# A change to a kernel

A Trainium2 kernel in raw Bass. Each change is traced through the code before it is run; then its result is given, and at the end why.

## The inputs

From the reference program:

~~~python
kernel_name = 'mk_decoder_preln_d1_seqx_r8_9a05ab'
~~~

The reference program's inputs, by name, type and shape:

~~~text
x: float32 [4, 256, 256]
ctx_512: float32 [4, 256, 64]
L0_attn_Wq: float32 [256, 1024]
L0_attn_Wk: float32 [256, 2048]
L0_attn_Wv: float32 [256, 2048]
L0_attn_Wb: float32 [256, 16]
L0_attn_Wa: float32 [256, 8]
L0_attn_A_log: float32 [8]
L0_attn_dt_bias: float32 [8]
L0_attn_conv_q_w: float32 [1024, 1, 4]
L0_attn_conv_k_w: float32 [2048, 1, 4]
L0_attn_conv_v_w: float32 [2048, 1, 4]
L0_attn_Wg: float32 [256, 1024]
L0_attn_norm_w: float32 [128]
L0_attn_Wo: float32 [1024, 256]
L0_xattn_Wq: float32 [64, 64]
L0_xattn_Wk: float32 [64, 64]
L0_xattn_gamma_raw: float32 []
L0_ffn_gate_w: float32 [8, 256]
L0_ffn_base_gate_up: float32 [256, 1408]
L0_ffn_base_down: float32 [704, 256]
L0_ffn_expert_gate_up: float32 [8, 256, 1408]
L0_ffn_expert_down: float32 [8, 704, 256]
~~~

## The kernel

This version passes the check below. Parts that the changes do not touch are left out, as marked.

~~~python
from contextlib import ExitStack
import numpy as np
import concourse.bass as bass
from concourse import mybir
F32 = mybir.dt.float32
ALU = mybir.AluOpType
ACT = mybir.ActivationFunctionType
P = 128
BATCH, SEQ, HID = 4, 256, 256
T = BATCH * SEQ
KT_H = HID // P
TT_N = T // P
HEADS, DH = 8, 128
STEPS = 64
CH = SEQ // STEPS
MU = 2 * STEPS
BC = BATCH * CH
NB = 32
BLOCKS = MU // NB
HALF = NB // 2
CONV = 4
EPS = 1e-5
CTX = 64
TOPK = int(SEQ * 0.3)
ROUNDS = -(-TOPK // 8)
LN_EXP = "natural_log_exp_and_others"
K_PROJ = 10
EXPERTS = 8
JOBS = 2 * T // P + EXPERTS - 1
SLOT_TILES = JOBS + JOBS % 2
def mask_table():
    j = np.arange(P)[:, None]
    i = np.arange(P)[None, :]
    out = {"ident": (i == j), "ones": np.ones((P, P)), "strict": (i > j)}
    t = np.arange(P)[:, None]
    out["cum"] = (t <= i // 2) & (t < STEPS)
    out["rest"] = (t > i // 2) & (t < STEPS)
    out["even"] = i == 2 * t
    out["odd"] = i == 2 * t + 1
    tt = np.arange(STEPS)[None, :]
    out["upto"] = t <= tt
    out["seen"] = t // 2 <= tt
    c = np.zeros((P, 16))
    c[:, 3] = EPS
    c[:, 4] = 1.0
    c[:, 5] = -0.5
# ... lines 47 to 50 left out
    out["filled"] = np.broadcast_to(P * np.arange(TT_N), (P, TT_N))
    return {k: v.astype(np.float32) for k, v in out.items()}
MASKS = mask_table()
MASK_AT = {}
# ... lines 55 to 58 left out
MASK_W = _at
def some(v):
    return not isinstance(v, int) or v > 0
class Head:
    def __init__(self, h, par, use):
        self.h, self.par, self.use = h, par, use
def run_heads(step):
    head = lambda h: Head(h, h % 2, h // 2) if 0 <= h < HEADS else None
    for s in range(HEADS + 3):
        step(head(s), head(s - 1), head(s - 2), head(s - 3))
def b_items():
    out = [("gram", b) for b in range(BATCH)]
    for b in range(BATCH):
        out += [("qk", b), ("vtok", b)]
    for kind in LEVEL_KINDS:
        if kind == "t64":
            out += [("kend", b) for b in range(BATCH)]
        out += [(kind, u) for u in range(2)]
    return out
LEVEL_KINDS = ("p32", "t32", "x32", "p64", "t64")
ITEMS = b_items()
B_ITEMS = len(ITEMS)
AT = {item: i for i, item in enumerate(ITEMS)}
QK_END = AT["qk", BATCH - 1] + 1
V_END = AT["vtok", BATCH - 1] + 1
PRE = 3 * BATCH
PER_HEAD = {k: sum(1 for kind, _ in ITEMS if kind == k) for k in dict(ITEMS)}
LEVEL_SLOT = {8: ("p32",), 9: ("t32",), 10: ("x32",), 11: ("p64",)}
def attention(nc, ctx, t, dram):
    sb, sem = t["sb"], t["sem"]
    masks = sb("masks", [P, MASK_W])
    def mask(name, rows=P):
        at, n = MASK_AT[name]
        return masks[0:rows, at:at + n]
    ident, ones = mask("ident"), mask("ones")
    eps, one = (mask("scal")[:, i:i + 1] for i in (3, 4))
    minus_half, half = (mask("scal")[:, i:i + 1] for i in (5, 6))
# ... lines 96 to 102 left out
    rows = sb("rows", [STEPS, 2, HEADS])
    eA = sb("eA", [STEPS, HEADS])
    g_sb = sb("g_sb", [STEPS, HEADS, BC])
    beta_sb = sb("beta_sb", [STEPS, 2, HEADS, BC])
    scal = sb("scal", [P, HEADS, 4, BC])
    cw = sb("cw", [P, HEADS, 5, CONV])
    normw = sb("normw", [P, 1])
    wbuf = [sb(f"wbuf{i}", [P, KT_H, 5, DH]) for i in range(2)]
    wo = [sb(f"wo{i}", [P, HID]) for i in range(2)]
    wg = [sb(f"wg{i}", [P, KT_H, DH]) for i in range(2)]
    cwh = [sb(f"cwh{i}", [P, 5, CONV]) for i in range(2)]
    sh = [sb(f"sh{i}", [P, 4, BC]) for i in range(2)]
    kT = [sb(f"kT{i}", [P, BATCH, CH, MU]) for i in range(2)]
    qE = [sb(f"qE{i}", [P, BATCH, CH, STEPS]) for i in range(2)]
    vtok = [sb(f"vtok{i}", [P, BATCH, CH, DH]) for i in range(2)]
    mq = [sb(f"mq{i}", [P, BATCH, CH, STEPS]) for i in range(2)]
    gate = [sb(f"gate{i}", [P, T]) for i in range(2)]
    y = [sb(f"y{i}", [P, 2, SEQ]) for i in range(2)]
    kraw = sb("kraw", [P, 2 * T])
    qraw = sb("qraw", [P, T])
    vraw = sb("vraw", [P, 2 * T])
    ksum = sb("ksum", [P, BC])
    kn = sb("kn", [P, BC])
    beta_n = sb("beta_n", [P, BC])
    minus_beta = sb("minus_beta", [P, BC])
    qn = sb("qn", [P, HEADS, TT_N])
    factor = sb("factor", [P, TT_N])
    kend = sb("kend", [P, BATCH, CH, DH])
    osq = sb("osq", [P, T])
    sq = [osq[:, i * 512:(i + 1) * 512] for i in range(2)]
    gm = sb("gm", [STEPS, BC, STEPS])
    dx = sb("dx", [P, BC, STEPS])
    ex = sb("ex", [P, BC, STEPS])
    dm = sb("dm", [P, BC, STEPS])
    aT = sb("aT", [P, BATCH, CH, MU])
    TT = [sb(f"TT{i}", [P, BATCH, CH, MU]) for i in range(2)]
    X1 = sb("X1", [P, BC, STEPS])
    P32 = sb("P32", [P, BC, NB])
    XP = sb("XP", [P, BC, STEPS])
    blk = sb("blk", [P, NB, NB])
    inv = sb("inv", [P, HALF, NB])
    term = sb("term", [P, 136])
    a_blocks = nc.dram_tensor("a_blocks", (BC * BLOCKS * NB * NB,), F32, kind="Internal").ap()
    inverses = nc.dram_tensor("inverses", (BC * BLOCKS * NB * NB,), F32, kind="Internal").ap()
    R = sb("R", [P, BATCH, DH])
    U = R
    S = sb("S", [P, BATCH, DH])
    oT = sb("oT", [P, BATCH, SEQ])
    og = oT[:, :, :].rearrange("p b t -> p (b t)")
    bankA, bankB, bankC = t["banks"][0:2], t["banks"][2:6], t["banks"][6:8]
    zs = vraw[0:STEPS, 0:BC * 24].rearrange("p (n c) -> p n c", c=24)
    zt = vraw[0:STEPS, 512:512 + 768].rearrange("p (i n) -> p i n", i=3)
# ... lines 155 to 185 left out
    sp_step = sem("sp_step")
    g_done = sem("g_done")
    beta_done = sem("beta_done")
    scal_mm = sem("scal_mm")
    scal_done = sem("scal_done")
    pre_free = sem("pre_free")
    w_in0 = sem("w_in0")
    w_in1 = sem("w_in1")
    wo_in0 = sem("wo_in0")
    wo_in1 = sem("wo_in1")
    cwh_done = sem("cwh_done")
    sh_done = sem("sh_done")
    proj_done = sem("proj_done")
    gate_mm = sem("gate_mm")
    evac_done = sem("evac_done")
    conv_step = sem("conv_step")
    silu_done = sem("silu_done")
    gate_done = sem("gate_done")
    gm_done = sem("gm_done")
    dmat_done = sem("dmat_done")
    dexp_done = sem("dexp_done")
    dm_done = sem("dm_done")
    sq_done = sem("sq_done")
    norm_mm = sem("norm_mm")
    sums_done = sem("sums_done")
    beta_step = sem("beta_step")
    kn_done = sem("kn_done")
    osums_done = sem("osums_done")
    factor_done = sem("factor_done")
    qe_done = sem("qe_done")
    b_mm = sem("b_mm")
    at_done = sem("at_done")
    qk_used = sem("qk_used")
    kend_done = sem("kend_done")
    vtok_done = sem("vtok_done")
    p32_done = sem("p32_done")
    t32_done = sem("t32_done")
    x32_done = sem("x32_done")
    p64_done = sem("p64_done")
    tt_done = sem("tt_done")
    tt_zero = sem("tt_zero")
    zeros_done = sem("zeros_done")
    a_out = sem("a_out")
    blk_in = sem("blk_in")
    inv_step = sem("inv_step")
    inv_done = sem("inv_done")
    inv_out = sem("inv_out")
    x1_done = sem("x1_done")
    tt_in = sem("tt_in")
    ks_mm = sem("ks_mm")
    r_done = sem("r_done")
    u_mm = sem("u_mm")
    u_done = sem("u_done")
# ... lines 239 to 251 left out
    wo_in = [wo_in0, wo_in1]
    raised = {"pe": [o_mm, oss_mm, u_mm, wo_mm], "dve": [acc_done, og_step], "act": [osq_done]}
    def raise_once(eng, who):
        for n in raised[who]:
            eng.sem_inc(n, 1)
    left = {"gram": at_done, "qk": qk_used, "kend": kend_done, "vtok": vtok_done, "p32": p32_done, "t32": t32_done, "x32": x32_done, "p64": p64_done, "t64": tt_done}
    def a_free(pe, kind, i, h):
        if kind == "decay":
            if i < 2:
                if some(h):
                    pe.wait_ge(sums_done, 6 * h - 1 + i)
            else:
                pe.wait_ge(dexp_done, 4 * h + i - 1)
        elif kind == "proj":
            if i < 2:
                pe.wait_ge(dexp_done, 4 * h + 3 + i)
            elif i < 7:
                pe.wait_ge(conv_step, 30 * h + 3 * i - 3)
            else:
                pe.wait_ge(conv_step, 30 * h + 3 * i)
        elif kind == "norm":
            if i == 0:
                pe.wait_ge(conv_step, 30 * h + 18)
            elif i < 4:
                pe.wait_ge(sums_done, 6 * h + i)
            elif some(h):
                pe.wait_ge(gate_done, 2 * h - 5 + i)
            elif i == 4:
                pe.wait_ge(conv_step, 30 * h + 30)
            else:
                pe.wait_ge(sums_done, 6 * h + 4)
        elif isinstance(h, int) and h == HEADS - 1:
            pe.wait_ge(sums_done, 6 * HEADS - 1 + i)
        elif i == 0:
            pe.wait_ge(conv_step, 30 * (h + 1) + 30)
        else:
            pe.wait_ge(sums_done, 6 * (h + 1) + 4)
    proj_bank = lambda p: p % 2 if p < 6 else 0
    norm_bank = lambda i: 1 if i < 4 else i % 2
    def b_free(pe, idx, h):
        if idx >= 4:
            kind, k = ITEMS[idx - 4]
            pe.wait_ge(left[kind], PER_HEAD[kind] * h + k + 1)
        elif not isinstance(h, int) or h > 0:
            kind, k = ITEMS[idx - 4 + B_ITEMS]
            pe.wait_ge(left[kind], PER_HEAD[kind] * (h - 1) + k + 1)
    def sync_program(sp):
        sp.dma_start(ctok.rearrange("p (n d) -> p n d", d=CTX),
                     dram["ctx"].rearrange("b s d -> (b s) d").rearrange("(n p) d -> p n d", p=P)).then_inc(ctx_in, 16)
# ... lines 301 to 322 left out
        def gather(B):
            sp.wait_ge(at_done, 4 * B.h + 4)
            for q in range(BLOCKS):
                rows_ = slice(q * NB, (q + 1) * NB)
                sp.dma_start(diag[q], aT[rows_, :, :, rows_].rearrange("p b c n -> p (b c) n")).then_inc(a_out, 16)
            sp.wait_ge(a_out, 16 * BLOCKS * (B.h + 1))
            for k in range(2):
                sp.dma_start(blk[k * STEPS:(k + 1) * STEPS, :, :].rearrange("p r i -> p (r i)"), blocks).then_inc(blk_in, 16)
        def scatter(B):
            sp.wait_ge(inv_done, B.h + 1)
            for k in range(2):
                sp.dma_start(solved[k], inv[k * STEPS:(k + 1) * STEPS, :, :]).then_inc(inv_out, 16)
            sp.wait_ge(inv_out, 32 * (B.h + 1))
            sp.wait_ge(tt_zero, B.h + 1)
            for q in range(BLOCKS):
                rows_ = slice(q * NB, (q + 1) * NB)
                sp.dma_start(TT[B.par][rows_, :, :, rows_].rearrange("p b c n -> p (b c) n"), back[q]).then_inc(tt_in, 16)
        def step(A, B, C, E):
            if B:
                gather(B)
            if A:
# ... lines 344 to 348 left out
                for i, (w, j) in enumerate((("Wq", 0), ("Wk", 0), ("Wk", 1), ("Wv", 0), ("Wv", 1))):
                    src = dram[w].rearrange("(k p) (j h n) -> p k j h n", p=P, n=DH, h=HEADS)[:, :, j, A.h, :]
                    sp.dma_start(wbuf[A.par][:, :, i, :], src).then_inc(w_in[A.par], 16)
            if B:
                scatter(B)
                if B.h >= 2:
                    sp.wait_ge(wo_mm, 4 * (B.h - 1) + 1)
                sp.dma_start(wg[B.par][:, :, :], dram["Wg"].rearrange("(k p) (h n) -> h p k n", p=P, n=DH)[B.h]).then_inc(wo_in[B.par], 16)
                sp.dma_start(wo[B.par][:, :], dram["Wo"].rearrange("(h p) n -> h p n", p=P)[B.h]).then_inc(wo_in[B.par], 16)
            if B and B.h == 0:
# ... lines 359 to 362 left out
    PROJ = [1, 2, 0, 3, 4]
    def context_products(pe):
        mm = nc.tensor.matmul
        pe.wait_ge(ctx_in, 48)
        for i in range(11):
            bank = bankC[i % 2]
            if some(i - 1):
                pe.wait_ge(ctx_used, i - 1)
            if i < 2:
                for k in range(4):
                    last = nc.tensor.transpose(bank[0:CTX, k * P:(k + 1) * P], ctok[:, (4 * i + k) * CTX:(4 * i + k + 1) * CTX], ident)
            elif i == 2:
                for k in range(2):
                    last = nc.tensor.transpose(bank[0:CTX, k * CTX:(k + 1) * CTX], wqk[:, k * CTX:(k + 1) * CTX], ident[0:CTX, 0:CTX])
            elif i < 7:
                pe.wait_ge(ctx_used, 3)
                w, half = (i - 3) // 2, (i - 3) % 2
                last = mm(bank[0:CTX, :], wqkT[:, w * CTX:(w + 1) * CTX], hT[:, half * 512:(half + 1) * 512], start=True, stop=True)
            else:
                pe.wait_ge(ctx_used, 7)
                for k in range(2):
                    n = 2 * (i - 7) + k
                    last = mm(bank[:, k * SEQ:(k + 1) * SEQ], qcT[:, n * P:(n + 1) * P],
                              kcT[:, n // 2 * SEQ:(n // 2 + 1) * SEQ], start=True, stop=True)
            last.then_inc(ctx_mm, 1)
    def context_copies(act):
        dst = [hT[:, 0:512], hT[:, 512:T], wqkT, qcT[:, 0:512], qcT[:, 512:T], kcT[:, 0:512], kcT[:, 512:T]] \
            + [simout[:, i * 512:(i + 1) * 512] for i in range(4)]
        for i, d in enumerate(dst):
            act.wait_ge(ctx_mm, i + 1)
            rows_, cols = d.shape[0], d.shape[1]
            nc.scalar.activation(d, bankC[i % 2][0:rows_, 0:cols], ACT.Copy).then_inc(ctx_used, 1)
    def tensor_program(pe):
        mm = nc.tensor.matmul
        raise_once(pe, "pe")
        pe.wait_ge(masks_in, 16)
# ... lines 399 to 407 left out
        for bc in range(BC):
            for kt in range(KT_H):
                last = mm(bankA[0][0:STEPS, bc * 24:(bc + 1) * 24], xnT[:, kt, bc * STEPS:(bc + 1) * STEPS], wab[:, kt, :],
                          start=kt == 0, stop=kt == 1)
        last.then_inc(z_mm, 1)
        pe.wait_ge(g_done, 1)
        pe.wait_ge(beta_done, 1)
        gf = g_sb[:, :, :].rearrange("p h n -> p (h n)")
        for i, m in enumerate(("cum", "rest", "ones")):
            mm(bankA[1][:, i * P:(i + 1) * P], mask(m, STEPS), gf, start=True, stop=True)
        for i, m in enumerate(("even", "odd")):
            last = mm(bankA[1][:, 3 * P:4 * P], mask(m, STEPS), beta_sb[:, i, :, :].rearrange("p h n -> p (h n)"),
                      start=i == 0, stop=i == 1)
        last.then_inc(scal_mm, 1)
        pe.wait_ge(scal_done, 4)
        def proj(A, p):
            wblk = PROJ[p // 2]
            if p == 0:
                pe.wait_ge(w_in[A.par], 5 * 16 * (A.use + 1))
            a_free(pe, "proj", p, A.h)
            for kt in range(KT_H):
                last = mm(bankA[proj_bank(p)][:, :], wbuf[A.par][:, kt, wblk, :], xnT[:, kt, (p % 2) * 512:(p % 2 + 1) * 512],
                          start=kt == 0, stop=kt == 1)
            last.then_inc(proj_done, 1)
        def gates(B):
            pe.wait_ge(wo_in[B.par], 32 * (B.use + 1))
            for i in range(2):
                a_free(pe, "gate", i, B.h)
                for kt in range(KT_H):
                    last = mm(bankA[i][:, :], wg[B.par][:, kt, :], xnT[:, kt, i * 512:(i + 1) * 512], start=kt == 0, stop=kt == 1)
                last.then_inc(gate_mm, 1)
        def decays(A, these):
            pe.wait_ge(gm_done, A.h + 1)
            for i in these:
                a_free(pe, "decay", i, A.h)
                mm(bankA[i % 2][:, :], mask("rest" if i < 2 else "ones", STEPS),
                   gm[:, (i % 2) * 8:(i % 2 + 1) * 8, :].rearrange("p n t -> p (n t)"),
                   start=True, stop=True).then_inc(dmat_done, 1)
        def norm(A, i):
            pe.wait_ge(sq_done, 6 * A.h + i + 1)
            a_free(pe, "norm", i, A.h)
            for c in range(4):
                last = mm(bankA[norm_bank(i)][:, c:c + 1], sq[i % 2][:, c * P:(c + 1) * P], ones[:, 0:1], start=True, stop=True)
            last.then_inc(norm_mm, 1)
        def b_item(idx, B):
            kind, n = ITEMS[idx]
            h, par, bank = B.h, B.par, bankB[(B_ITEMS * B.h + idx) % 4]
            b_free(pe, idx, h)
            if kind in ("gram", "qk", "vtok", "kend"):
                b = n
                if kind != "kend" and b == 0:
                    pe.wait_ge(silu_done, 10 * h + 10)
                if kind == "kend" and b == 0:
                    pe.wait_ge(kt_copied, 4 * h + 4)
                for c in range(CH):
                    out = bank[:, c * P:(c + 1) * P]
                    kc = kraw[:, (b * CH + c) * MU:(b * CH + c + 1) * MU]
                    if kind == "gram":
                        last = mm(out, kc, kc, start=True, stop=True)
                    elif kind == "qk":
                        at = (b * CH + c) * STEPS
                        last = mm(bank[:, c * STEPS:(c + 1) * STEPS], kc, qraw[:, at:at + STEPS], start=True, stop=True)
                    elif kind == "kend":
                        last = nc.tensor.transpose(out, kT[par][:, b, c, :], ident)
                    else:
                        at = (b * CH + c) * MU
                        last = nc.tensor.transpose(out, vraw[:, at:at + MU], ident)
                last.then_inc(b_mm, 1)
                return
            if kind == "p32":
                pe.wait_ge(at_done, 4 * h + 2 * n + 2)
                pe.wait_ge(x1_done, 2 * h + 2)
            elif kind == "t32":
                pe.wait_ge(p32_done, 2 * h + n + 1)
            elif kind == "x32":
                pe.wait_ge(t32_done, 2 * h + n + 1)
            elif kind == "p64":
                pe.wait_ge(x32_done, 2 * h + n + 1)
            else:
                pe.wait_ge(p64_done, 2 * h + n + 1)
            for k in range(BC // 2):
                m = n * (BC // 2) + k
                a_m, t_m = aT[:, m // CH, m % CH, :], TT[par][:, m // CH, m % CH, :]
                cols = slice(k * STEPS, (k + 1) * STEPS)
                if kind == "p32":
                    last = mm(bank[:, cols], a_m, X1[:, m, :], start=True, stop=True)
                elif kind == "t32":
                    last = mm(bank[0:32, cols], P32[:, m, :], t_m.rearrange("p (g s c) -> p g s c", s=2, c=32)[:, :, 1, :], start=True, stop=True)
                elif kind == "x32":
                    last = nc.tensor.transpose(bank[0:64, cols], t_m[0:64, 0:64], ident[0:64, 0:64])
                elif kind == "p64":
                    last = mm(bank[64:128, cols], a_m[0:64, 64:128], XP[0:64, m, :], start=True, stop=True)
                else:
                    last = mm(bank[0:64, cols], XP[64:128, m, :], t_m[64:128, 64:128], start=True, stop=True)
            last.then_inc(b_mm, 1)
        def scan(C, slot):
            c, ph = slot // 3, slot % 3
            h, par = C.h, C.par
            if ph == 0 and c > 0:
                for b in range(BATCH):
                    if some(12 * h + 4 * c):
                        pe.wait_ge(s_done, 12 * h + 4 * c)
                    last = mm(bankC[0][:, b * P:(b + 1) * P], kT[par][:, b, c, :], S[:, b, :], start=True, stop=True)
                last.then_inc(ks_mm, 1)
            if ph == 1:
                if c > 0:
                    if some(4 * h + c):
                        pe.wait_ge(o_done, 4 * h + c)
                elif not isinstance(h, int) or h > 0:
                    if some(4 * h):
                        pe.wait_ge(acc_done, 4 * h + 1)
                if c == 0:
                    pe.wait_ge(tt_done, 2 * h + 2)
                for b in range(BATCH):
                    if c > 0:
                        pe.wait_ge(r_done, 12 * h + 4 * (c - 1) + b + 1)
                    last = mm(bankC[1][:, b * P:(b + 1) * P], TT[par][:, b, c, :], R[:, b, :] if c else vtok[par][:, b, c, :],
                              start=True, stop=True)
                last.then_inc(u_mm, 1)
            if ph == 2:
                pe.wait_ge(u_done, 4 * h + c + 1)
                if c == 0:
                    pe.wait_ge(qe_done, 2 * h + 2)
                for b in range(BATCH):
                    out = bankC[1][:, b * STEPS:(b + 1) * STEPS]
                    if c > 0:
                        mm(out, S[:, b, :], qE[par][:, b, c, :], start=True, stop=False)
                    last = mm(out, U[:, b, :], mq[par][:, b, c, :], start=c == 0, stop=True)
                last.then_inc(o_mm, 1)
                if c < CH - 1:
                    for b in range(BATCH):
                        last = mm(bankC[0][:, b * P:(b + 1) * P], kend[:, b, c, :], U[:, b, :], start=True, stop=True)
                    last.then_inc(s_mm, 1)
        def out_sums(C):
            pe.wait_ge(o_done, 4 * C.h + 4)
            pe.wait_ge(osq_done, C.h + 2)
            for n in range(TT_N):
                last = mm(bankC[0][:, n:n + 1], osq[:, n * P:(n + 1) * P], ones[:, 0:1], start=True, stop=True)
            last.then_inc(oss_mm, 1)
        def out_proj(C):
            pe.wait_ge(og_step, C.h + 2)
            pe.wait_ge(osums_done, C.h + 1)
            for n in range(4):
                if n >= 2:
                    if some(4 * C.h + n - 1):
                        pe.wait_ge(acc_done, 4 * C.h + n)
                for k in range(2):
                    tile = 2 * n + k
                    last = mm(bankC[n % 2][:, k * HID:(k + 1) * HID], og[:, tile * P:(tile + 1) * P], wo[C.par][:, :],
                              start=True, stop=True)
                last.then_inc(wo_mm, 1)
        def step(A, B, C, E):
            if B:
                for idx in range(PRE):
                    b_item(idx, B)
            if E:
                out_sums(E)
            if A:
                decays(A, (0, 1))
            if E:
                out_proj(E)
            for slot in range(12):
# ... lines 570 to 587 left out
    def scalar_program(act):
# ... lines 589 to 603 left out
        n1, n2 = BC * HEADS, BC * HEADS * 2
        a(zs[:, :, :], bankA[0][0:STEPS, 0:BC * 24].rearrange("p (n c) -> p n c", c=24), ACT.Copy).then_inc(sp_step, 1)
        act.wait_ge(sp_step, 3)
        a(zt[:, 1, 0:n1], zt[:, 1, 0:n1], ACT.Exp).then_inc(sp_step, 1)
# ... lines 608 to 611 left out
        act.wait_ge(scal_mm, 1)
        v = bankA[1][:, :].rearrange("p (i h n) -> p i h n", i=4, h=HEADS)
        for i, f in enumerate((ACT.Exp, ACT.Exp, ACT.Exp, ACT.Copy)):
            a(scal[:, :, i, :], v[:, i, :, :], f).then_inc(scal_done, 1)
        def evac(A, p):
            act.wait_ge(proj_done, K_PROJ * A.h + p + 1)
            if some(10 * A.h + p - 1):
                act.wait_ge(silu_done, 10 * A.h + p - 1)
            if p == 0:
                act.wait_ge(cwh_done, A.h + 1)
            cb = PROJ[p // 2]
            a(y[p % 2][:, :, :].rearrange("p b t -> p (b t)"), bankA[proj_bank(p)][:, :], ACT.Copy,
              scale=cwh[A.par][:, cb, 3:4]).then_inc(evac_done, 1)
        def silu(A, p):
# ... lines 626 to 631 left out
            if p == 4 and some(A.h):
                act.wait_ge(qe_done, 2 * A.h)
            if p == 6 and (not isinstance(A.h, int) or A.h > 0):
                if some(B_ITEMS * (A.h - 1) + V_END):
                    act.wait_ge(b_mm, B_ITEMS * (A.h - 1) + V_END)
# ... lines 637 to 642 left out
        def gates(B):
            if isinstance(B.h, int) and B.h == 0:
                act.wait_ge(slots_zeroed, 16 * SLOT_TILES)
            for i in range(2):
                if some(2 * B.h + 1 + i):
                    act.wait_ge(gate_mm, 2 * B.h + 1 + i)
                if not isinstance(B.h, int) or B.h >= 2:
                    act.wait_ge(og_step, B.h)
                a(gate[B.par][:, i * 512:(i + 1) * 512], bankA[i][:, :], ACT.Silu).then_inc(gate_done, 1)
        def decays(A, these):
            nc.scalar.preload_act_table_set(LN_EXP)
            for i in these:
                act.wait_ge(dmat_done, 4 * A.h + i + 1)
                if i == 0:
                    if some(4 * A.h):
                        act.wait_ge(at_done, 4 * A.h)
                if i == 2:
                    if some(2 * A.h):
                        act.wait_ge(qe_done, 2 * A.h)
                dst = (dx if i < 2 else ex)[:, (i % 2) * 8:(i % 2 + 1) * 8, :]
                a(dst.rearrange("p n t -> p (n t)"), bankA[i % 2][:, :], ACT.Exp).then_inc(dexp_done, 1)
        def square(A, i):
            if i >= 2:
                act.wait_ge(norm_mm, 6 * A.h + i - 1)
            if i == 0 and (not isinstance(A.h, int) or A.h >= 2):
                act.wait_ge(oss_mm, A.h - 1)
            act.wait_ge(silu_done, 10 * A.h + (4 if i < 4 else 6))
            src = kraw[:, i * 512:(i + 1) * 512] if i < 4 else qraw[:, (i - 4) * 512:(i - 3) * 512]
            a(sq[i % 2], src, ACT.Square).then_inc(sq_done, 1)
        def out_square(C, head):
            act.wait_ge(o_done, 4 * C.h + 4)
            act.wait_ge(oss_mm, C.h + 1)
            act.wait_ge(norm_mm, 6 * head + 6)
            a(osq[:, :], oT[:, :, :].rearrange("p b t -> p (b t)"), ACT.Square).then_inc(osq_done, 1)
        def keep_k(B):
            for b in range(BATCH):
                if b == 0:
                    act.wait_ge(silu_done, 10 * B.h + 10)
                if b == 0 and (not isinstance(B.h, int) or B.h >= 2):
                    act.wait_ge(ks_mm, 3 * (B.h - 1))
                    act.wait_ge(b_mm, B_ITEMS * (B.h - 1))
                a(kT[B.par][:, b, :, :].rearrange("p c n -> p (c n)"), kraw[:, b * 512:(b + 1) * 512], ACT.Copy).then_inc(kt_copied, 1)
        def copy_b(idx, B):
            kind, n = ITEMS[idx]
            if kind not in ("vtok", "p32", "t32", "x32", "p64", "t64"):
                return
            act.wait_ge(b_mm, B_ITEMS * B.h + idx + 1)
            bank = bankB[(B_ITEMS * B.h + idx) % 4]
            if kind == "vtok":
                b = n
# ... lines 693 to 696 left out
                for c in range(CH):
                    last = a(vtok[B.par][:, b, c, :], bank[:, c * P:(c + 1) * P], ACT.Copy, scale=kn[:, b * CH + c:b * CH + c + 1])
                last.then_inc(vtok_done, 1)
                return
            ms = slice(n * (BC // 2), (n + 1) * (BC // 2))
            full = bank[:, :].rearrange("p (m c) -> p m c", c=STEPS)
            tt = TT[B.par][:, :, :, :].rearrange("p b c n -> p (b c) n")
            if kind == "p32":
# ... lines 705 to 717 left out
        def scan(C, slot):
            c, ph = slot // 3, slot % 3
            if ph == 2:
                act.wait_ge(o_mm, 4 * C.h + c + 2)
                if c == 0:
                    act.wait_ge(og_step, C.h + 1)
                    act.wait_ge(osq_done, C.h + 1)
                a(oT[:, :, c * STEPS:(c + 1) * STEPS], bankC[1][:, 0:BATCH * STEPS].rearrange("p (b t) -> p b t", b=BATCH),
                  ACT.Copy).then_inc(o_done, 1)
        def step(A, B, C, E):
# ... lines 728 to 757 left out
    def vector_program(dve):
# ... lines 759 to 776 left out
        dve.wait_ge(sp_step, 7)
        v.scalar_tensor_tensor(out=zt[:, 0, 0:n1], in0=zt[:, 0, 0:n1], scalar=0.0, in1=zt[:, 1, 0:n1], op0=ALU.max,
                               op1=ALU.add).then_inc(sp_step, 1)
        dve.wait_ge(sp_step, 8)
# ... lines 781 to 790 left out
        def conv(A, p):
            dve.wait_ge(evac_done, 10 * A.h + p + 1)
            cb = PROJ[p // 2]
            src = bankA[proj_bank(p)][:, :].rearrange("p (b t) -> p b t", b=2)
            for k in range(1, CONV):
                if k > 1:
                    topk(A, 2 * p + k - 2)
                    if some(30 * A.h + 3 * p + k - 1):
                        dve.wait_ge(conv_step, 30 * A.h + 3 * p + k - 1)
                if k < 3:
                    if some(2 * ROUNDS * A.h + 2 * p + k - 1):
                        dve.wait_ge(topk_step, 2 * ROUNDS * A.h + 2 * p + k - 1)
                if k == 1 and p == 0:
                    dve.wait_ge(sim_in[A.par], 16 * (A.use + 1))
                v.scalar_tensor_tensor(out=y[p % 2][:, :, k:], in0=src[:, :, 0:SEQ - k], scalar=cwh[A.par][:, cb, 3 - k:4 - k],
                                       in1=y[p % 2][:, :, k:], op0=ALU.mult, op1=ALU.add).then_inc(conv_step, 1)
        def topk(A, k):
            w = simw[A.par][:, :]
            if k == 2 * ROUNDS - 1:
                at = (TOPK - 1) % 8
                ins = v.tensor_copy(thr[:, A.h:A.h + 1], m8[:, at:at + 1])
            elif k % 2 == 0:
                ins = v.max(out=m8[:, :], in_=w)
            else:
                ins = v.match_replace(out=w, in_to_replace=m8[:, :], in_values=w, imm_value=-3.0e38)
            ins.then_inc(topk_step, 1)
        def norm_sum(A, i):
            dve.wait_ge(norm_mm, 6 * A.h + i + 1)
            bank = bankA[norm_bank(i)][:, 0:4]
            if i < 4:
                if i == 0 and some(A.h):
                    dve.wait_ge(kn_done, A.h)
                v.tensor_scalar(ksum[:, 4 * i:4 * i + 4], bank, 1e-24, None, ALU.max).then_inc(sums_done, 1)
            else:
                v.tensor_scalar(qn[:, :, (i - 4) * 4:(i - 3) * 4][:, A.h, :], bank, 1e-24, DH * EPS, ALU.max, ALU.mult).then_inc(sums_done, 1)
        def fold_beta(A):
            if some(A.h):
                dve.wait_ge(dm_done, 2 * A.h)
                dve.wait_ge(sh_done, A.h)
            dve.wait_ge(sums_done, 6 * A.h + 4)
            v.reciprocal(beta_n[:, :], ksum[:, :]).then_inc(beta_step, 1)
            dve.wait_ge(beta_step, 3 * A.h + 1)
            v.scalar_tensor_tensor(out=minus_beta[:, :], in0=beta_n[:, :], scalar=-1.0, in1=scal[:, :, 3, :][:, A.h, :], op0=ALU.mult,
                                   op1=ALU.mult).then_inc(beta_step, 1)
            dve.wait_ge(beta_step, 3 * A.h + 2)
            v.tensor_tensor(beta_n[:, :], beta_n[:, :], scal[:, :, 3, :][:, A.h, :], ALU.mult).then_inc(beta_step, 1)
        def evac_b(idx, B):
            kind, n = ITEMS[idx]
            b = n
            if kind not in ("gram", "qk", "kend"):
                return
            dve.wait_ge(b_mm, B_ITEMS * B.h + idx + 1)
            bank = bankB[(B_ITEMS * B.h + idx) % 4][:, :]
            if kind == "gram":
                if b == 0:
                    dve.wait_ge(dm_done, 2 * B.h + 2)
                v.tensor_tensor(aT[:, b, :, :].rearrange("p c (t j) -> p (c t) j", j=2), bank.rearrange("p (t j) -> p t j", j=2),
                                dx[:, b * CH:(b + 1) * CH, :].rearrange("p c (n a) -> p (c n) a", a=1).to_broadcast([P, CH * STEPS, 2]),
                                ALU.mult).then_inc(at_done, 1)
            elif kind == "qk":
                if b == 0 and (not isinstance(B.h, int) or B.h >= 2):
                    if some(4 * (B.h - 1)):
                        dve.wait_ge(o_mm, 4 * (B.h - 1) + 1)
                v.tensor_tensor(mq[B.par][:, b, :, :].rearrange("p c n -> p (c n)"), bank[:, 0:CH * STEPS],
                                dm[:, b * CH:(b + 1) * CH, :].rearrange("p c n -> p (c n)"), ALU.mult).then_inc(qk_used, 1)
            else:
                if b == 0:
                    dve.wait_ge(sh_done, B.h + 1)
                v.tensor_tensor(kend[:, b, :, :], bank.rearrange("p (c n) -> p c n", c=CH),
                                sh[B.par][:, 1, b * CH:(b + 1) * CH].rearrange("p (c a) -> p c a", a=1).to_broadcast([P, CH, DH]),
                                ALU.mult).then_inc(kend_done, 1)
        def turn_blocks(B):
            dve.wait_ge(tt_in, 16 * BLOCKS * (B.h + 1))
            if B.h == 0:
                dve.wait_ge(zeros_done, 1)
            else:
                dve.wait_ge(b_mm, B_ITEMS * (B.h - 1) + AT["p32", 1] + 1)
            tt = TT[B.par][:, :, :, :].rearrange("p b c n -> p (b c) n")
            for g in range(2):
                rows_ = slice(2 * g * NB, (2 * g + 1) * NB)
                v.transpose(X1[rows_, :, g * NB:(g + 1) * NB], tt[rows_, :, rows_]).then_inc(x1_done, 1)
        def scan(C, slot):
            c, ph = slot // 3, slot % 3
            h, par = C.h, C.par
            if ph == 0 and c > 0:
                if some(3 * h + c):
                    dve.wait_ge(ks_mm, 3 * h + c)
                for b in range(BATCH):
                    v.scalar_tensor_tensor(out=R[:, b, :], in0=bankC[0][:, b * P:(b + 1) * P],
                                           scalar=sh[par][:, 0, b * CH + c:b * CH + c + 1], in1=vtok[par][:, b, c, :],
                                           op0=ALU.mult, op1=ALU.add).then_inc(r_done, 1)
            if ph == 1:
                dve.wait_ge(u_mm, 4 * h + c + 2)
                if c == 0:
                    if some(4 * h):
                        dve.wait_ge(o_mm, 4 * h + 1)
                v.tensor_tensor(U[:, :, :], bankC[1][:, :].rearrange("p (b n) -> p b n", b=BATCH),
                                sh[par][:, 3, :].rearrange("p (b c a) -> p b c a", b=BATCH, a=1)[:, :, c, :].to_broadcast([P, BATCH, DH]),
                                ALU.mult).then_inc(u_done, 1)
            if ph == 2 and c < CH - 1:
                dve.wait_ge(s_mm, 3 * h + c + 1)
                for b in range(BATCH):
                    if c == 0:
                        v.tensor_copy(S[:, b, :], bankC[0][:, b * P:(b + 1) * P]).then_inc(s_done, 1)
                    else:
                        v.scalar_tensor_tensor(out=S[:, b, :], in0=S[:, b, :], scalar=sh[par][:, 2, b * CH + c:b * CH + c + 1],
                                               in1=bankC[0][:, b * P:(b + 1) * P], op0=ALU.mult, op1=ALU.add).then_inc(s_done, 1)
        def out_gate(C):
            dve.wait_ge(osq_done, C.h + 2)
            v.scalar_tensor_tensor(out=og[:, :], in0=oT[:, :, :].rearrange("p b t -> p (b t)"), scalar=normw[:, 0:1],
                                   in1=gate[C.par][:, :], op0=ALU.mult, op1=ALU.mult).then_inc(og_step, 1)
        def out_rms(E):
            dve.wait_ge(oss_mm, E.h + 2)
            v.scalar_tensor_tensor(out=factor[:, :], in0=bankC[0][:, 0:TT_N], scalar=1.0 / DH, in1=qn[:, E.h, :],
                                   op0=ALU.mult, op1=ALU.add).then_inc(osums_done, 1)
        def out_add(E):
            dve.wait_ge(factor_done, E.h + 1)
            for n in range(4):
                dve.wait_ge(wo_mm, 4 * E.h + n + 2)
                for k in range(2):
                    tile = 2 * n + k
                    last = v.scalar_tensor_tensor(out=acc[:, tile, :], in0=bankC[n % 2][:, k * HID:(k + 1) * HID],
                                                  scalar=factor[:, tile:tile + 1], in1=acc[:, tile, :], op0=ALU.mult, op1=ALU.add)
                last.then_inc(acc_done, 1)
        def step(A, B, C, E):
            if B:
                for idx in range(PRE):
                    evac_b(idx, B)
            if E:
                out_rms(E)
                out_add(E)
            for slot in range(12):
                if B:
                    if slot == 7:
                        turn_blocks(B)
                if C:
                    scan(C, slot)
                if A and slot < 10:
# ... lines 929 to 939 left out
    def gpsimd_program(pool):
# ... lines 941 to 946 left out
        pool.wait_ge(scal_done, 4)
        g.tensor_scalar(scal[:, :, 0, :], scal[:, :, 0, :], -1.0, None, ALU.mult).then_inc(scal_done, 1)
        pool.wait_ge(scal_done, 5)
        def start(A):
            h = A.h
            if not isinstance(h, int) or h >= 2:
                if some(30 * (h - 1)):
                    pool.wait_ge(conv_step, 30 * (h - 1))
            g.tensor_copy(cwh[A.par][:, :, :].rearrange("p a k -> p (a k)"),
                          cw[:, :, :, :].rearrange("p h a k -> p h (a k)")[:, h, :]).then_inc(cwh_done, 1)
            if some(4 * h):
                pool.wait_ge(dmat_done, 4 * h)
            g.tensor_tensor(gm[:, :, :], g_sb[:, h, :].rearrange("p (n a) -> p n a", a=1).to_broadcast([STEPS, BC, STEPS]),
                            mask("upto", STEPS).rearrange("p (a n) -> p a n", a=1).to_broadcast([STEPS, BC, STEPS]),
                            ALU.mult).then_inc(gm_done, 1)
        def norm(A):
            pool.wait_ge(sums_done, 6 * A.h + 4)
            if some(4 * A.h):
                pool.wait_ge(vtok_done, 4 * A.h)
            g.tensor_tensor(kn[:, :], ksum[:, :], half.to_broadcast([P, BC]), ALU.pow).then_inc(kn_done, 1)
        def out_rms(E):
            pool.wait_ge(osums_done, E.h + 1)
            g.tensor_tensor(factor[:, :], factor[:, :], minus_half.to_broadcast([P, TT_N]), ALU.pow).then_inc(factor_done, 1)
        def decays(A):
            h = A.h
            pool.wait_ge(dexp_done, 4 * h + 2)
            if some(4 * h):
                pool.wait_ge(qk_used, 4 * h)
            g.tensor_tensor(dm[:, :, :], dx[:, :, :], mask("seen").rearrange("p (a n) -> p a n", a=1).to_broadcast([P, BC, STEPS]),
                            ALU.mult).then_inc(dm_done, 1)
        def fold_beta(A):
            h = A.h
            pool.wait_ge(dm_done, 2 * h + 1)
            pool.wait_ge(beta_step, 3 * h + 3)
            g.tensor_tensor(dx[:, :, :], dx[:, :, :], minus_beta[:, :].rearrange("p (n a) -> p n a", a=1).to_broadcast([P, BC, STEPS]),
                            ALU.mult).then_inc(dm_done, 1)
        def scalars(A):
            h = A.h
            if not isinstance(h, int) or h >= 2:
                pool.wait_ge(r_done, 12 * (h - 1))
                pool.wait_ge(u_done, 4 * (h - 1))
                pool.wait_ge(s_done, 12 * (h - 1))
            g.tensor_copy(sh[A.par][:, 0:3, :].rearrange("p a k -> p (a k)"),
                          scal[:, :, 0:3, :].rearrange("p h a k -> p h (a k)")[:, h, :])
            g.tensor_copy(sh[A.par][:, 3, :], beta_n[:, :]).then_inc(sh_done, 1)
        def q_decay(A):
            for i in range(2):
                pool.wait_ge(silu_done, 10 * A.h + 5 + i)
                if i == 0:
                    pool.wait_ge(dexp_done, 4 * A.h + 4)
                    if not isinstance(A.h, int) or A.h >= 2:
                        if some(4 * (A.h - 1)):
                            pool.wait_ge(o_mm, 4 * (A.h - 1) + 1)
                g.tensor_tensor(qE[A.par][:, 2 * i:2 * i + 2, :, :].rearrange("p b c t -> p (b c t)"), qraw[:, i * 512:(i + 1) * 512],
                                ex[:, i * 8:(i + 1) * 8, :].rearrange("p n t -> p (n t)"), ALU.mult).then_inc(qe_done, 1)
        def clear(B):
            if B.h == 0:
                pool.wait_ge(ctx_used, 11)
            elif B.h == 1:
                pool.wait_ge(sim_out, 64)
            else:
                pool.wait_ge(u_mm, 4 * (B.h - 1) + 1)
            stale = TT[B.par][:, :, :, 3 * NB:].rearrange("p b c n -> p (b c) n")
            g.memset(stale if B.h >= 2 else TT[B.par][:, :, :, :].rearrange("p b c n -> p (b c n)"), 0.0).then_inc(tt_zero, 1)
# ... lines 1011 to 1044 left out
        run_heads(step)
    return {"sync": sync_program, "pe": tensor_program, "act": scalar_program, "dve": vector_program, "pool": gpsimd_program}
FF = 704
FFH = FF // 2
FT = -(-FF // P)
FT_ROWS = [min(P, FF - k * P) for k in range(FT)]
WAYS = EXPERTS + 1
BACK_EARLY = 8
BASE_FIRST = 6
def feed_forward(nc, t, dram):
    sb, sem, acc, thr = t["sb"], t["sem"], t["acc"], t["thr"]
# ... lines 1056 to 1058 left out
    masks = sb("f_masks", [P, MASK_W])
    at, _ = MASK_AT["ident"]
    ident = masks[:, at:at + P]
    at, _ = MASK_AT["scal"]
# ... lines 1063 to 1146 left out
    def free(eng):
        eng.wait_ge(t["acc_done"], 4 * HEADS + 1)
# ... lines 1149 to 1154 left out
        def fetch(m, par, use):
            if not isinstance(m, int) or m >= 2:
                sp.wait_ge(f_at_mm, 2 * (m + BASE_FIRST) - 6)
            sp.dma_start(xg[par][:, :], dram["slots_x"][m]).then_inc(xg_in[par], 16)
# ... lines 1159 to 1179 left out
        def store(m, par):
            sp.wait_ge(f_y, m + 1)
            sp.dma_start(dram["slots_y"][m], yb[par][:, :]).then_inc(y_out[par], 16)
# ... lines 1183 to 1198 left out
    def tensor_program(pe):
        mm = nc.tensor.matmul
# ... lines 1201 to 1232 left out
        def ranks():
            pe.wait_ge(f_picked, 1)
            m = picked[:, 0, :, :].rearrange("p n e -> p (n e)")
            mm(dn[1][:, 64:128], later, m, start=True, stop=True)
            mm(dn[1][:, 128:192], ones_m, m, start=True, stop=True).then_inc(f_rank_mm, 1)
        def gate_up(job, xt, e, part):
            for c in (2 * part, 2 * part + 1):
                at = (c % 2) * FF + (c // 2) * FFH
                if some(job):
                    pe.wait_ge(f_act, 2 * job - 1 + c // 2)
                for k in range(KT_H):
                    last = mm(gu[c][:, 0:FFH], xt[:, k, :], wgu[:, e, k, at:at + FFH], start=k == 0, stop=k == 1)
                last.then_inc(f_gu_mm, 1)
        def base(job, n):
            pe.wait_ge(f_w_landed, 1)
            return lambda part: gate_up(job, x2T[:, :, n * P:(n + 1) * P], 0, part)
        def routed(m, par):
            e = pe.value_load(expi[0:1, m:m + 1] if isinstance(m, int) else expi[0:1, bass.ds(m, 1)], min_val=0, max_val=EXPERTS - 1)
            pe.wait_ge(f_w_landed, e + 2)
            pe.wait_ge(f_xgt, 2 * m + 2)
            return (lambda part: gate_up(m + BASE_FIRST, xgT[par], e + 1, part)), e + 1
        def turn_job(job, par, e, products, turn=None):
            if products:
                products(0)
# ... lines 1257 to 1306 left out
    def scalar_program(act):
# ... lines 1308 to 1314 left out
        def inv_std(i):
            if some(TT_N * (i + 1)):
                act.wait_ge(f_mv, TT_N * (i + 1))
            a(lnv[:, :], mv[:, i, :, 1], ACT.Ln, bias=eps).then_inc(f_rstd, 1)
            act.wait_ge(f_rstd, 2 * i + 1)
            a(rstd[:, i, :], lnv[:, :], ACT.Exp, scale=-0.5).then_inc(f_rstd, 1)
# ... lines 1321 to 1329 left out
        def silu(job, half):
            act.wait_ge(f_gu_mm, 4 * job + 2 * half + 1)
            if some(job):
                act.wait_ge(f_act, 2 * job - 1 + half)
            a(sg[:, half, :], gu[2 * half][:, 0:FFH], ACT.Silu).then_inc(f_silu, 1)
        def copy_t(job, par, turn=None):
            if not isinstance(job, int) or job >= 2:
                act.wait_ge(f_dn_mm, job - 1)
            for half in range(2):
                act.wait_ge(f_at_mm, 2 * job + half + 1)
                if turn is not None:
                    a(xgT[turn][:, half, :], tr[half][:, 3 * P:4 * P], ACT.Copy).then_inc(f_xgt, 1)
                if half == 0:
                    a(aT[:, par, 0:3, :].rearrange("p k c -> p (k c)"), tr[0][:, 0:3 * P], ACT.Copy).then_inc(f_at, 1)
                else:
                    a(aT[:, par, 3:5, :].rearrange("p k c -> p (k c)"), tr[1][:, 0:2 * P], ACT.Copy)
                    a(aT[0:FT_ROWS[-1], par, 5, :], tr[1][0:FT_ROWS[-1], 2 * P:3 * P], ACT.Copy).then_inc(f_at, 1)
        def turn_job(job, par, turn=None):
            silu(job + 1, 0)
            copy_t(job, par, turn)
            silu(job + 1, 1)
# ... lines 1351 to 1365 left out
        def link(ins):
            count[0] += 1
            ins.then_inc(chain, 1)
            dve.wait_ge(chain, count[0])
        def moments(i):
            for n in range(TT_N):
                if i:
                    dve.wait_ge(f_x2, 2 * n + 2)
                v.bn_stats(stats[:, n, :], acc[:, n, :]).then_inc(f_stats, 1)
            for n in range(TT_N):
                dve.wait_ge(f_stats, TT_N * i + n + 1)
                v.bn_aggr(mv[:, i, n, :], stats[:, n, :]).then_inc(f_mv, 1)
# ... lines 1378 to 1423 left out
        def weigh():
            dve.wait_ge(f_exp, 1)
            link(v.tensor_scalar(small[:, 2, :], small[:, 1, :], 1.0, None, ALU.add))
            link(v.reciprocal(small[:, 2, :], small[:, 2, :]))
            link(v.tensor_tensor(small[:, 3, :], small[:, 1, :], small[:, 2, :], ALU.mult))
# ... lines 1429 to 1456 left out
        def gated(job, par):
            for half in range(2):
                dve.wait_ge(f_silu, 2 * job + half + 1)
                dve.wait_ge(f_gu_mm, 4 * job + 2 * half + 2)
                if half == 0 and not (isinstance(job, int) and job < 2):
                    dve.wait_ge(f_at_mm, 2 * job - 2)
                v.tensor_tensor(av[:, par, half * FFH:(half + 1) * FFH], sg[:, half, :], gu[2 * half + 1][:, 0:FFH],
                                ALU.mult).then_inc(f_act, 1)
        def add_base(job, n):
            dve.wait_ge(f_dn_mm, job + 1)
            v.tensor_tensor(acc[:, n, :], dn[job % 2][:, 0:HID], acc[:, n, :], ALU.add).then_inc(f_add, 1)
        def keep_routed(m, par, use):
            dve.wait_ge(f_dn_mm, m + BASE_FIRST + 1)
            dve.wait_ge(y_out[par], 16 * use + 1)
            v.tensor_copy(yb[par][:, :], dn[par][:, 0:HID]).then_inc(f_y, 1)
            dve.wait_ge(f_y, m + 1)
            dve.sem_inc(f_add, 1)
        def add_back(k):
            n, j = k // 2, k % 2
            dve.wait_ge(back_in[k % 4], 16 * (k // 4 + 1))
            if some(k):
                dve.wait_ge(f_back, k)
            v.scalar_tensor_tensor(out=acc[:, n, :], in0=back[k % 4][:, :], scalar=small[:, 2 + j, n:n + 1], in1=acc[:, n, :],
                                   op0=ALU.mult, op1=ALU.add).then_inc(f_back, 1)
# ... lines 1481 to 1507 left out
    def gpsimd_program(pool):
# ... lines 1509 to 1514 left out
        for n in range(TT_N):
            for j in range(2):
                g.indirect_dma_start(out=rows_x, out_offset=bass.IndirectOffsetOnAxis(ap=slot[:, j, n:n + 1], axis=0),
                                     in_=xn2[:, n, :], in_offset=None).then_inc(f_scattered, 16)
        pool.wait_ge(y_out[0], 16 * ((JOBS + 1) // 2) + 1)
        pool.wait_ge(y_out[1], 16 * (JOBS // 2) + 1)
# ... lines 1521 to 1526 left out
def build(nc, dram):
    with ExitStack() as ctx:
        t = {}
        t["sem"] = lambda name: ctx.enter_context(nc.semaphore(name))
        t["banks"] = [ctx.enter_context(nc.psum_tensor(f"bank{i}", [P, 512], F32)) for i in range(8)]
        keep = lambda name, shape, dt=F32: ctx.enter_context(nc.sbuf_tensor(name, shape, dt))
        t["acc"] = keep("acc", [P, TT_N, HID])
        t["thr"] = keep("thr", [P, TT_N])
        with ExitStack() as first:
            t["sb"] = lambda name, shape, dt=F32: first.enter_context(nc.sbuf_tensor(name, shape, dt))
# ... lines 1537 to 1541 left out
        def _(sp):
            one["sync"](sp)
            two["sync"](sp)
        @block.tensor
        def _(pe):
            one["pe"](pe)
            two["pe"](pe)
        @block.scalar
        def _(act):
            one["act"](act)
            two["act"](act)
        @block.vector
        def _(dve):
            one["dve"](dve)
            two["dve"](dve)
        @block.gpsimd
        def _(pool):
            one["pool"](pool)
            two["pool"](pool)
NAMES = {"x": "x", "ctx": "ctx_512", "Wcq": "L0_xattn_Wq", "Wck": "L0_xattn_Wk", "gamma": "L0_xattn_gamma_raw",
# ... lines 1562 to 1566 left out
def kernel(**inputs):
# ... lines 1568 to 1573 left out
    for short, name in NAMES.items():
# ... lines 1575 to 1578 left out
        dram[short] = nc.dram_tensor(f"in_{short}", a.shape, _mybir.dt.from_np(a.dtype), kind="ExternalInput").ap()
    table = _np.concatenate([MASKS[k] for k in MASKS], axis=1)
    arrays["in_masks"] = table
    dram["masks"] = nc.dram_tensor("in_masks", table.shape, F32, kind="ExternalInput").ap()
    dram["sim"] = nc.dram_tensor("similarities", (TT_N, P, SEQ), F32, kind="Internal").ap()
    dram["slots_x"] = nc.dram_tensor("slots_x", (SLOT_TILES, P, HID), F32, kind="Internal").ap()
    dram["slots_y"] = nc.dram_tensor("slots_y", (JOBS, P, HID), F32, kind="Internal").ap()
    dram["out"] = nc.dram_tensor("out_0", (BATCH, SEQ, HID), F32, kind="ExternalOutput").ap()
# ... lines 1587 to 1590 left out
~~~

## The check

Each version is built for the chip and then run in the instruction-level simulator with its race detector on. The run must end, and the outputs must be finite and agree with the reference within bounds. A version can fail by a data race, a semaphore race, a deadlock, NaN or inf, wrong values, a read of memory that it has not written, or a refusal by the build. The simulator fills memory that was never written with NaN and refuses most reads of bytes that still belong to an earlier tile. The race detector takes semaphore waits and drains, with what follows from them, as order. Queue order serves between TensorE's matmuls and transposes, except in the row-tile case below; on another engine it does not order a compute instruction's write after an earlier compute instruction's read, whatever the distance. It also counts as data races, when nothing orders them, two engines on one PSUM bank and 32-partition quadrant, reads included; two matmuls from different row tiles of one tiling mode into one bank and quadrant; and two Pool instructions in which different Q7 cores both read or both write the same 16 partitions, the cores being counted from each operand's start partition. A wait on an engine's compute instruction covers its earlier compute instructions. Most reads of SBUF or PSUM bytes last written under another tensor's name are refused, padding included.

## Change 1, to the kernel above

~~~diff
--- before.py
+++ after.py
@@ -124,9 +124,11 @@
     ksum = sb("ksum", [P, BC])
     kn = sb("kn", [P, BC])
     beta_n = sb("beta_n", [P, BC])
+    turned = sb("turned", [P, 512])
     minus_beta = sb("minus_beta", [P, BC])
     qn = sb("qn", [P, HEADS, TT_N])
     factor = sb("factor", [P, TT_N])
+    oturned = sb("oturned", [P, 2 * P])
     kend = sb("kend", [P, BATCH, CH, DH])
     osq = sb("osq", [P, T])
     sq = [osq[:, i * 512:(i + 1) * 512] for i in range(2)]
@@ -207,10 +209,12 @@
     dm_done = sem("dm_done")
     sq_done = sem("sq_done")
     norm_mm = sem("norm_mm")
+    turn_done = sem("turn_done")
     sums_done = sem("sums_done")
     beta_step = sem("beta_step")
     kn_done = sem("kn_done")
     osums_done = sem("osums_done")
+    osums_turned = sem("osums_turned")
     factor_done = sem("factor_done")
     qe_done = sem("qe_done")
     b_mm = sem("b_mm")
@@ -273,7 +277,7 @@
             if i == 0:
                 pe.wait_ge(conv_step, 30 * h + 18)
             elif i < 4:
-                pe.wait_ge(sums_done, 6 * h + i)
+                pass
             elif some(h):
                 pe.wait_ge(gate_done, 2 * h - 5 + i)
             elif i == 4:
@@ -446,8 +450,10 @@
         def norm(A, i):
             pe.wait_ge(sq_done, 6 * A.h + i + 1)
             a_free(pe, "norm", i, A.h)
-            for c in range(4):
-                last = mm(bankA[norm_bank(i)][:, c:c + 1], sq[i % 2][:, c * P:(c + 1) * P], ones[:, 0:1], start=True, stop=True)
+            at = i * P if i < 4 else 0
+            for q in range(4):
+                last = mm(bankA[norm_bank(i)][32 * q:32 * q + 32, at:at + P], ones[:, 0:32],
+                          sq[i % 2].rearrange("p (c t) -> p c t", t=P)[:, :, 32 * q:32 * q + 32], start=True, stop=True)
             last.then_inc(norm_mm, 1)
         def b_item(idx, B):
             kind, n = ITEMS[idx]
@@ -541,8 +547,9 @@
         def out_sums(C):
             pe.wait_ge(o_done, 4 * C.h + 4)
             pe.wait_ge(osq_done, C.h + 2)
-            for n in range(TT_N):
-                last = mm(bankC[0][:, n:n + 1], osq[:, n * P:(n + 1) * P], ones[:, 0:1], start=True, stop=True)
+            for q in range(4):
+                last = mm(bankC[0][32 * q:32 * q + 32, 0:2 * P], ones[:, 0:32],
+                          osq[:, :].rearrange("p (n t) -> p n t", t=P)[:, :, 32 * q:32 * q + 32], start=True, stop=True)
             last.then_inc(oss_mm, 1)
         def out_proj(C):
             pe.wait_ge(og_step, C.h + 2)
@@ -815,14 +822,21 @@
                 ins = v.match_replace(out=w, in_to_replace=m8[:, :], in_values=w, imm_value=-3.0e38)
             ins.then_inc(topk_step, 1)
         def norm_sum(A, i):
+            if i < 3:
+                return
             dve.wait_ge(norm_mm, 6 * A.h + i + 1)
-            bank = bankA[norm_bank(i)][:, 0:4]
-            if i < 4:
-                if i == 0 and some(A.h):
+            n = 16 if i == 3 else 4
+            if A.h or i > 3:
+                dve.wait_ge(sums_done, 6 * A.h + (0 if i == 3 else i))
+            v.transpose(turned[:, 0:32 * n], bankA[norm_bank(i)][:, 0:32 * n]).then_inc(turn_done, 1)
+            dve.wait_ge(turn_done, 3 * A.h + i - 2)
+            got = turned[:, 0:32 * n].rearrange("p (n r) -> p n r", r=32)[:, :, 0]
+            if i == 3:
+                if some(A.h):
                     dve.wait_ge(kn_done, A.h)
-                v.tensor_scalar(ksum[:, 4 * i:4 * i + 4], bank, 1e-24, None, ALU.max).then_inc(sums_done, 1)
+                v.tensor_scalar(ksum[:, :], got, 1e-24, None, ALU.max).then_inc(sums_done, 4)
             else:
-                v.tensor_scalar(qn[:, :, (i - 4) * 4:(i - 3) * 4][:, A.h, :], bank, 1e-24, DH * EPS, ALU.max, ALU.mult).then_inc(sums_done, 1)
+                v.tensor_scalar(qn[:, :, (i - 4) * 4:(i - 3) * 4][:, A.h, :], got, 1e-24, DH * EPS, ALU.max, ALU.mult).then_inc(sums_done, 1)
         def fold_beta(A):
             if some(A.h):
                 dve.wait_ge(dm_done, 2 * A.h)
@@ -901,7 +915,11 @@
                                    in1=gate[C.par][:, :], op0=ALU.mult, op1=ALU.mult).then_inc(og_step, 1)
         def out_rms(E):
             dve.wait_ge(oss_mm, E.h + 2)
-            v.scalar_tensor_tensor(out=factor[:, :], in0=bankC[0][:, 0:TT_N], scalar=1.0 / DH, in1=qn[:, E.h, :],
+            if E.h:
+                dve.wait_ge(osums_done, E.h)
+            v.transpose(oturned[:, :], bankC[0][:, 0:2 * P]).then_inc(osums_turned, 1)
+            dve.wait_ge(osums_turned, E.h + 1)
+            v.scalar_tensor_tensor(out=factor[:, :], in0=oturned[:, :].rearrange("p (n r) -> p n r", r=32)[:, :, 0], scalar=1.0 / DH, in1=qn[:, E.h, :],
                                    op0=ALU.mult, op1=ALU.add).then_inc(osums_done, 1)
         def out_add(E):
             dve.wait_ge(factor_done, E.h + 1)
~~~

### Trace

1. Hunks, in order.
- Two SBUF tensors: `turned` [128,512] F32 (2048 B per partition) and `oturned` [128,256] F32 (1024 B).
- Two semaphores: `turn_done`, `osums_turned`.
- `a_free` "norm", i = 1..3: the PE wait `sums_done >= 6h+i` becomes `pass`.
- PE `norm`: four matmuls with stationary `ones[:, 0:32]`, output quadrant q, columns `at:at+128`. Four i share bankA[1]; i = 4 and 5 use columns 0:128 of banks 0 and 1.
- PE `out_sums`: the same form over `osq`, into bankC[0] columns 0:256.
- DVE `norm_sum`: i < 3 returns; i = 3 transposes 512 columns and adds 4 to `sums_done`; i = 4 and 5 transpose 128 columns.
- DVE `out_rms`: a transpose into `oturned`, then the old formula.

2. Shapes of `norm`. `sq[i % 2]` is [128,512], viewed as [128,4,128]. The slice 32q:32q+32 gives [128,4,32], 128 moving columns. The stationary operand is 128×32, so the output is [32,128], equal to `[32*q:32*q+32, at:at+P]`. For i = 3, `at` = 384 and the end is 512, exactly one 2 KiB bank. In `out_sums` the view is [128,8,32], 256 columns, against `0:2 * P`. Both fit.

3. Is each value the right one? The output row m, column 32c+t of quadrant q holds the sum over partitions of sq[:, 128c+32q+t], the same in all 32 rows. The Trainium skill on VectorE says its transpose handles independent 32×32 blocks. So turned[32q+t, 32c+m] equals bank[32q+m, 32c+t]. Taking m = 0 gives token 128c+p in `got[p, c]`. The old code put the sum of `sq[:, c*P+p]` at partition p, column c. For i = 3, block 4i'+c lands in `ksum[:, 4i'+c]`, as before. For i = 4 and 5, n = 4 matches the four columns of `qn`. In `out_rms` n = 8 = TT_N. Values agree.

4. Are column tiles at 96 legal, and does `start=True` hurt earlier i? The TensorE page allows output starts at 0/32/64/96 with M = 32. Rows are K = 128 for all, so no two row tiles occur. Start clears written bits of bank × quadrant, never data, per the PSUM page, and no matmul here accumulates. Data of i = 0..2 remains readable at i = 3.

5. The removed PE wait. It kept norm i from writing bankA[1] while DVE read result i-1. DVE now reads the results of i = 0..3 only in `norm_sum` i = 3, after `norm_mm >= 6h+4`, raised by the last matmul of i = 3. So i = 1..3 have no reader beside them. Before i = 0, the wait `conv_step >= 30h+18` covers conv p = 5, the last proj on bank 1; p = 6..9 use bank 0. Queue order serves the PE writes.

6. Next writer of bankA[1] after the big transpose. For h = 0, norm i = 5 waits `sums_done >= 4`. For h > 0, the gate i = 1 of head h-1 waits `sums_done >= 6h+4`, and norm 5 waits `gate_done >= 2h`. The +4 arrives on the `tensor_scalar`, which follows a wait on `turn_done`, so the PSUM read is finished. Decay i = 1 of the next head waits 6(h+1), after norm 5. Decay i = 0 waits 6(h+1)-1, after norm 4. For head 7, gates wait 47 and 48. All close.

7. Counts of `sums_done`. Per head 4+1+1 = 6. Remaining waits use 6h+4, 6h+5, 6h+6. Values 6h+1..6h+3 were waited on only in the removed branch among printed lines. Does a +4 increment pass? The skill overview speaks of compute semaphores rising by 1, without showing a refusal; `then_inc` takes an amount. This remains a small build risk.

8. `turned` reuse. Head 0, i = 3: no earlier reader. i = 4 waits `sums_done >= 4`, i = 5 waits 5; head 1, i = 3 waits 6; head 7, i = 3 waits 42. Each covers the previous `tensor_scalar` that read `turned`. `turn_done` waits: 1, 2, 3, then 4; head 7: 22, 23, 24. Each read of `turned` follows its own transpose. All increments of each semaphore come from DVE instructions chained by waits, so none can be exchanged.

9. `ksum` overwrite. The Pool reader is covered by `kn_done >= h`, now before the single write. The DVE `reciprocal` is covered by its own `beta_step` wait in `fold_beta`. Readers after it (Pool norm, `fold_beta`) wait 6h+4.

10. Do the removed DVE waits on `norm_mm` at i = 0..2 guard anything else? `sq` is overwritten by ACT under `norm_mm >= 6h+i-1` for i >= 2, unchanged, and `out_square` waits 6·head+6. PE norm still waits `sq_done`. The DVE wait for i = 3 is the former one, and PE needs less from DVE now, so no cycle is added. The calls in DVE step lie in left-out lines; their order was already i ascending by the counts.

11. `out_sums` bankC[0]. Is the bank free? R reads finish under `r_done` waits in slot c = 3 phase 1; S reads finish under `s_done >= 12h+12` before ks of c = 3; `o_done >= 4h+4` comes later still. The bank was already exclusive for 8 columns, and 256 columns add no new party. `out_proj` waits `osums_done >= h+1`, raised after the transpose was awaited through `osums_turned`.

12. `oturned` reuse: head 1 waits `osums_done >= 1`, head 7 waits 7. `osums_turned` waits 1..8. `factor` is written later than before with the same preceding waits.

13. Operand rules. VectorE may read PSUM; transpose input and output are F32, whole multiples of 32 in both directions, output in SBUF. The passing code already transposes F32 blocks in `turn_blocks`, there from SBUF. `got` is a stride-32 read, all its bytes freshly written, under the same name. The `scalar_tensor_tensor` has both SBUF inputs at partition 0. All 32 rows of each PSUM quadrant are written, so the transpose meets no unwritten word.

14. Space. Printed attention tensors plus `acc` and `thr` come to roughly 190 KB; unseen ones (`xnT`, `simw`, `wab` and others) add perhaps 10 KB, against about 208 KiB usable. The growth is 3072 B. The exact total cannot be formed because those declarations are left out, so this stays a modest risk.

15. Weighing. No certain fault appears. The riskiest new access is the DVE transpose of 512 columns of bankA[1] beside PE; `dve.wait_ge(norm_mm, 6 * A.h + i + 1)` closes it before, and the `sums_done >= 6h+4` waits close it after. Remaining risks are the build's view of +4, the PSUM-source transpose and unseen space. The forecast is a pass.

Verdict before the run: it passes the check (chance of passing: 83 in 100).

### Result

The version passed the check.

## Why change 1 passed

A near version failed with a data race:

~~~text
RaceCondition: Single-core race (core 0)
WRITE(turned) without proper synchronization with prior op READ(turned) which is DVE instruction #88, but this WRITE is only synchronized with DVE instructions through #87.
Prior Instruction I-6151 : DVE TensorScalarPtr wait:S[turn_done]>=2 out=[dt.float32@qn_set:[[64, 128], [1, 4]]] in=[dt.float32@turned_set:[[512, 128], [32, 4]], 0.000000000000000000000001, 0.00128] op0=AluOpType.max reverse0=False op1=AluOpType.mult reverse1=False apply_transpose=False is_tensor_scalar_addr=False is_scalar_tensor_tensor=False is_tensor_tensor_scan=False negate_second_output=False  update:S[sums_done]++1
[cut]
~~~

From that version to this one:

~~~diff
--- before.py
+++ after.py
@@ -827,4 +827,6 @@
             dve.wait_ge(norm_mm, 6 * A.h + i + 1)
             n = 16 if i == 3 else 4
+            if A.h or i > 3:
+                dve.wait_ge(sums_done, 6 * A.h + (0 if i == 3 else i))
             v.transpose(turned[:, 0:32 * n], bankA[norm_bank(i)][:, 0:32 * n]).then_inc(turn_done, 1)
             dve.wait_ge(turn_done, 3 * A.h + i - 2)
@@ -914,4 +916,6 @@
         def out_rms(E):
             dve.wait_ge(oss_mm, E.h + 2)
+            if E.h:
+                dve.wait_ge(osums_done, E.h)
             v.transpose(oturned[:, :], bankC[0][:, 0:2 * P]).then_inc(osums_turned, 1)
             dve.wait_ge(osums_turned, E.h + 1)
~~~

The new `turned` is one buffer that DVE both fills and reads three times per head. The transpose for i = 5 overwrites what the `tensor_scalar` for i = 4 reads. The checker's rule, as stated, is that queue order on an engine other than TensorE does not order a write after an earlier read.

The near version's message names that pair's read: the `tensor_scalar` waiting `S[turn_done]>=2`, which is head 0, i = 4 (3·0 + 4 − 2 = 2), with `update:S[sums_done]++1`. The later WRITE of `turned` was synchronized only through #87, likely the i = 4 transpose itself, while the read is #88. The writer is not named; likely it is the i = 5 transpose.

The line that closes it is `dve.wait_ge(sums_done, 6 * A.h + (0 if i == 3 else i))`. At head 0 it waits 4 before i = 4 and 5 before i = 5; at head 1, i = 3 it waits 6. Each value is reached only when the last reader of `turned` has finished. The `+4` on the i = 3 `tensor_scalar` keeps these counts right.

`oturned` gets a like wait between heads: `if E.h:` with `dve.wait_ge(osums_done, E.h)`. There the order already followed from another wait: `out_add` waits `factor_done >= E.h + 1`, which Pool raises only after its own wait `osums_done >= E.h + 1`. No message covers that pair, and a version without this wait alone was not run.

On a chip. No chip run of this version is shown, and a pass in the simulator leaves that open.

The trace in hindsight. The forecast was right. Step 8 decided it: waits 4, 5, 6 and 42 on `sums_done` each cover the previous reader of `turned`; step 12 does the same for `oturned`. Step 11's two counts recount to 12h+12: `12 * h + 4 * c` with c = 3 for `s_done`, and `12 * h + 4 * (c - 1) + b + 1` with c = 3, b = 3 for `r_done`. The pass settles, for build and simulator only, the doubts about the +4 increment (step 7), the transpose from PSUM (step 13) and space (step 14, which rested on left-out declarations). Step 10 leaned on the left-out DVE `step` for call order.

To carry over. When a scratch buffer is added that one VectorE program fills and reads repeatedly, check that each refill waits, directly or through another engine's wait, on the semaphore raised by the last reader or by a later VectorE compute instruction, or stands behind an explicit drain, not just that each read waits on its own fill.
